# Cross-attention, grouped-query self-attention with rotary embedding, and top-2 mixture-of-experts layer

A Trainium2 kernel in raw Bass, and a series of changes to it. Each change is traced through the code, then its result is given.

The kernel handles 1024 tokens as `NP` = 8 tiles of 128 rows, and runs a first attention against a context, a causal grouped-query attention, and a routed feed-forward of eight experts. Each of the five engines has its own program, and named semaphores alone order them; sums that need precision are built from a rounded high part and its remainder. While the first attention runs, GPSIMD loads the next weights in parts, ScalarE rounds them and GPSIMD forms the remainders. Routing scatters token rows into per-expert regions of 8 blocks in DRAM, and VectorE builds a table `tab` giving every one of the `N_SLOTS` = 23 slots its weight buffer, load counts and block. The expert phase walks the slots with two row buffers `xs` and two expert weight buffers.

## The inputs

The reference program's inputs, by name, type and shape:

~~~text
x: float32 [16, 64, 256]
ctx_2048: float32 [16, 64, 256]
itok_B_779_1933: int32 [16]
L0_ffn_ln_w: float32 [256]
L0_ffn_ff_ln_w: float32 [256]
L0_ffn_wq: float32 [256, 2048]
L0_ffn_wk: float32 [256, 512]
L0_ffn_wv: float32 [256, 512]
L0_ffn_wo: float32 [2048, 256]
L0_ffn_gate_w: float32 [256, 8]
L0_ffn_w1: float32 [8, 256, 896]
L0_ffn_w3: float32 [8, 256, 896]
L0_ffn_w2: float32 [8, 896, 256]
~~~

## The kernel

This version passes the check below. Parts that the changes do not touch are left out, as marked.

~~~python
from contextlib import ExitStack
import math
import concourse.bass as bass
from concourse import mybir
F32 = mybir.dt.float32
F32R = mybir.dt.float32r
I32 = mybir.dt.int32
ALU = mybir.AluOpType
ACT = mybir.ActivationFunctionType
AX = mybir.AxisListType
U32 = mybir.dt.uint32
P = 128
B, S, D = 16, 64, 256
NP = B // 2
AH, AD = 8, 8
J, HH = 4, 2
TERMS = 3
KR = 1 + TERMS * AD
H, KVH, HD = 16, 4, 128
KT = D // P
GROUPS = H // KVH + 1
QKV = (H + 2 * KVH) * HD
B_SCALE = 1.0 / math.sqrt(HD)
MASKED = -1e30
LOADS_B = 10 + NP
E, FF = 8, 896
FT = FF // P
FA = 512
TA = FA // P
TOKENS = B * S
N_SLOTS = 2 * TOKENS // P + E - 1
REGION = TOKENS // P
BLOCKS = (E + 1) * REGION
CONSTS = dict(expert=(E,), region_row=(E,), steps=(E, REGION - 1), upto=(E, E), slot=(N_SLOTS,),
              per_expert=(3, E - 1), start=(4, N_SLOTS), store=(2, N_SLOTS))
R_STEPS = 11
EARLY = NP - 2
TABLE_STEPS = 18
ZEROED = 11 + 2 * J
A_SCALE = 1.0 / (math.sqrt(64) * math.log(20))
EPS = 1e-5
# ... lines 42 to 60 left out
RING_H, RING_L, RING_P, RING_O, RING_T, RING_USES = 0, 1, 2, 6, 10, 15
def ring_at(t, use):
    return 1 + GROUPS + RING_USES * t + use
def ahead(p, b, k):
    return p + (b + k) // 2, (b + k) % 2
def pixart_layer(nc, x, ctx_in, k_length, ln_w, ff_ln_w, wq, wk, wv, wo, gate_w, w1, w3, w2,
                 ident, upper, rope, causal, consts, out):
    ctx = ExitStack()
    with ctx:
        def sb(name, shape, dt=F32):
            return ctx.enter_context(nc.sbuf_tensor(name, shape, dt))
        def sem(name):
            return ctx.enter_context(nc.semaphore(name))
# ... lines 74 to 76 left out
        qk_dram = nc.dram_tensor("qk_split", [3, B, HH, J, AD, TERMS, D], F32, kind="Internal").ap()
        xg_dram = nc.dram_tensor("expert_rows", [BLOCKS * P, D], F32, kind="Internal").ap()
# ... lines 79 to 140 left out
        def tmp(name, shape, dt=F32):
            return stage.enter_context(nc.sbuf_tensor(name, shape, dt))
# ... lines 143 to 202 left out
        psum = ctx.enter_context(nc.psum_tensor("psum", [P, 8, 512], F32))
# ... lines 204 to 228 left out
        lg_ok, pos_ok, routed, sent, total_ok, table_ok, e21_ok = (sem(n) for n in (
            "lg_ok", "pos_ok", "routed", "sent", "total_ok", "table_ok", "e21_ok"))
        ld_e = [sem(f"ld_e{i}") for i in range(2)]
        xt_ok, xst_ok, hid_ok, silu_ok, g_ok, gt_ok, gts_ok, y_ok, ys_ok = (sem(n) for n in (
            "xt_ok", "xst_ok", "hid_ok", "silu_ok", "g_ok", "gt_ok", "gts_ok", "y_ok", "ys_ok"))
        ld_xs = [sem(f"ld_xs{i}") for i in range(2)]
        wr_y = [sem(f"wr_y{i}") for i in range(2)]
        got = [sem(f"got{t}") for t in range(NP)]
        ld_wq, whi_ok, wlo_ok, hlo_ok = (sem(n) for n in ("ld_wq", "whi_ok", "wlo_ok", "hlo_ok"))
        wlo_kv, stores_ok = sem("wlo_kv"), sem("stores_ok")
        mix_ok, placed, gates_ok, seen_ok = sem("mix_ok"), sem("placed"), sem("gates_ok"), sem("seen_ok")
        ld_x, ld_ctx, ld_c, ld_k = sem("ld_x"), sem("ld_ctx"), sem("ld_c"), sem("ld_k")
        zeroed = sem("zeroed")
        stats, veps_ok, rstd_ok, qn_ok = sem("stats"), sem("veps_ok"), sem("rstd_ok"), sem("qn_ok")
        qhi_ok, qlo_ok, khi_ok, klo_ok = sem("qhi_ok"), sem("qlo_ok"), sem("khi_ok"), sem("klo_ok")
        klen_ok, klog_ok, s_ok = sem("klen_ok"), sem("klog_ok"), sem("s_ok")
        vt_ps, vt_ok = sem("vt_ps"), sem("vt_ok")
        wr_q, wr_k = ([sem(f"{n}{i}") for i in range(2)] for n in ("wr_q", "wr_k"))
        ld_q = [sem(f"ld_q{i}") for i in range(2)]
# ... lines 248 to 252 left out
        ot_ok, x1_ok, wr_out = sem("ot_ok"), sem("x1_ok"), sem("wr_out")
        def write_term(queue, w, t, src, tiles, done):
            for b in range(2):
                dst = qk_dram[w].rearrange("(p b) h j d t c -> b t (h j d) p c", b=2)[b, t]
                queue.dma_start(dst[:, tiles, :], src[b * S:(b + 1) * S, tiles, :].bitcast(F32)).then_inc(done, 16)
        block = ctx.enter_context(nc.Block())
        @block.sync
        def _(sp):
# ... lines 261 to 264 left out
                with nc.allow_non_contiguous_dma(reason="16 lengths"):
                    sp.dma_start(klen_i[b * S:(b + 1) * S, :], src).then_inc(ld_k, 16)
            sp.dma_start(idn[:], ident).then_inc(ld_c, 16)
            first = slice(0, 2)
            sp.wait_ge(khi_ok, 1)
            write_term(sp, 2, 0, k_hi, first, wr_k[0])
            write_term(sp, 2, 1, k_hi, first, wr_k[0])
            sp.wait_ge(qhi_ok, 1)
            write_term(sp, 1, 0, q_hi, first, wr_q[0])
            write_term(sp, 1, 2, q_hi, first, wr_q[0])
            sp.wait_ge(klo_ok, 1)
            write_term(sp, 2, 2, k_lo, first, wr_k[0])
            sp.wait_ge(qlo_ok, 1)
            write_term(sp, 1, 1, q_lo, first, wr_q[0])
            sp.wait_ge(zeroed, ZEROED)
            sp.wait_ge(wr_k[0], 2 * TERMS * 16)
            sp.wait_ge(wr_q[0], 2 * TERMS * 16)
            def load_q(p, b):
                n = 2 * p + b
                for j in range(J):
                    src = qk_dram[1, bass.ds(n, 1), :, j].rearrange("o h d t c -> (o d t) h c")
                    sp.dma_start(q_b[b][32 * j + 1:32 * j + KR, :, :].bitcast(F32), src).then_inc(ld_q[b], 16)
            def load_k(p, b, dst, done):
                n = 2 * p + b
                for j in range(J):
                    src = qk_dram[2, bass.ds(n, 1), :, j].rearrange("o h d t c -> (o d t) h c")
# ... lines 291 to 295 left out
            def load_tile(p):
                for b in range(2):
                    n = 2 * p + b
                    sp.wait_ge(s1_ok, 4 * n + 4)
                    sp.wait_ge(zeroed, ZEROED)
                    load_k(p + 1, b, k_1, ld_k1)
                    sp.wait_ge(qm_ok, n + 1)
                    sp.wait_ge(qhi_ok, 1)
                    load_q(p + 1, b)
                    sp.wait_ge(s2_ok, 8 * (n + 1))
                    sp.wait_ge(qlo_ok, 1)
                    load_k(p + 1, b, k_2, ld_k2)
            load_tile(0)
            sp.wait_ge(wr_k[1], 2 * TERMS * 16)
            sp.wait_ge(wr_q[1], 2 * TERMS * 16)
            with sp.Fori(1, NP - 1) as p:
                load_tile(p)
            sp.wait_ge(cleared, 16 * NP)
            sp.wait_ge(sent, 2 * NP * 16)
            sp.wait_ge(table_ok, TABLE_STEPS)
            def slot_block(s):
                return sp.value_load(tab[0:1, 3, s], min_val=0, max_val=BLOCKS - 1)
            def load_rows(i, b, block):
                sp.dma_start(xs[b][:].rearrange("p (o d) -> p o d", o=1),
                             xg_blocks[:, bass.ds(block, 1), :]).then_inc(ld_xs[b], 16)
            def store_rows(i, b, block):
                sp.wait_ge(ys_ok, 2 * i + b + 1)
                if b == 0:
                    sp.wait_ge(cleared, 16 * NP)
                else:
                    sp.wait_ge(zeroed, ZEROED)
                sp.dma_start(xg_blocks[:, bass.ds(block, 1), :],
                             y_s[b][:].rearrange("p (o d) -> p o d", o=1)).then_inc(wr_y[b], 16)
            for b in range(2):
                load_rows(0, b, slot_block(slice(b, b + 1)))
            with sp.Fori(0, (N_SLOTS - 3) // 2) as i:
                for b in range(2):
                    s = 2 * i + b
                    following = slot_block(bass.ds(s + 2, 1))
                    this = slot_block(bass.ds(s, 1))
                    sp.wait_ge(xt_ok, s + 1)
                    load_rows(i + 1, b, following)
                    store_rows(i, b, this)
            for s in range(N_SLOTS - 3, N_SLOTS):
# ... lines 340 to 349 left out
                sp.wait_ge(wr_y[b], (N_SLOTS + 1 - b) // 2 * 16)
        @block.gpsimd
        def _(pool):
            nc.gpsimd.memset(zeros[:], 0.0).then_inc(filled, 1)
            nc.gpsimd.memset(mhalf[:], -0.5).then_inc(filled, 1)
            nc.gpsimd.memset(ones[:], 1.0).then_inc(filled, 1)
            nc.gpsimd.memset(seen[:], 0.0).then_inc(filled, 1)
            for i in range(2):
                nc.gpsimd.memset(q_b[i][:].bitcast(F32), 0.0).then_inc(zeroed, 1)
                nc.gpsimd.memset(k_1[i][:].bitcast(F32), 0.0).then_inc(zeroed, 1)
            nc.gpsimd.memset(k_2[0][:].bitcast(F32), 0.0).then_inc(zeroed, 1)
            pool.wait_ge(veps_ok, 1)
            pool.wait_ge(filled, 4)
            nc.gpsimd.tensor_tensor(rstd[:], veps[:], mhalf[:], ALU.pow).then_inc(rstd_ok, 1)
            nc.gpsimd.memset(v_t[:], 1.0).then_inc(zeroed, 1)
            nc.gpsimd.memset(k_2[1][:].bitcast(F32), 0.0).then_inc(zeroed, 1)
            for i in range(2):
                nc.gpsimd.memset(negmax[i][:], 0.0).then_inc(zeroed, 1)
                nc.gpsimd.memset(v_b[i][:], 0.0).then_inc(zeroed, 1)
            pool.wait_ge(zeroed, 11)
            for i in range(2):
                for j in range(J):
                    nc.gpsimd.memset(k_2[i][32 * j:32 * j + 1, :, j, :].bitcast(F32), 1.0).then_inc(zeroed, 1)
            pool.wait_ge(zeroed, ZEROED)
            pool.wait_ge(vt_ok, 8)
            def take_values(p, b, first=False):
                n = 2 * p + b
                if not first:
                    pool.wait_ge(pv_ok, n - 1)
                pool.wait_ge(zeroed, ZEROED)
                nc.gpsimd.tensor_copy(v_b[b][:, :, :, 0:AD + 1],
                                      v_t[:, :, bass.ds(n, 1), :, :].rearrange("p a o h d -> p a (o h) d")).then_inc(vb_ok, 1)
            take_values(0, 0, True)
            take_values(0, 1, True)
            pool.wait_ge(filled, 1)
            def load_part(p):
                heads = bass.ds(p * (H // NP) * HD, H // NP * HD)
                pool.dma_start(raw_q, wq.rearrange("(k p) n -> p k n", p=P)[:, :, heads]).then_inc(ld_wq, 16)
                heads = bass.ds(p * (H // NP), H // NP)
                pool.dma_start(wo_s[:, heads, :], wo.rearrange("(h p) n -> p h n", p=P)[:, heads, :]).then_inc(ld_w, 16)
            def clear_part(p):
                pool.dma_start(xg_blocks[:, bass.ds(p * (BLOCKS // NP), BLOCKS // NP), :],
                              zeros[:].rearrange("p (o d) -> p o d", o=1).broadcast_to([P, BLOCKS // NP, D])).then_inc(cleared, 16)
# ... lines 393 to 398 left out
            for dst, src in (
                    (gw[:], gate_w.rearrange("(k p) n -> p k n", p=P)),
                    (ffw[:], ff_ln_w.rearrange("(o d) -> o d", o=1).broadcast_to([P, D])),
                    (cos_sin[:], rope), (mask[:], causal), (upp[:], upper), (cst[:], consts)):
                pool.dma_start(dst, src).then_inc(ld_w, 16)
            with nc.allow_non_contiguous_dma(reason="256 weights, one per partition and tile"):
                for k in range(KT):
                    pool.dma_start(lnw[:, k:k + 1], ln_w.rearrange("(k p o) -> k p o", p=P, o=1)[k]).then_inc(ld_w, 16)
            pool.wait_ge(wr_k[1], 2 * TERMS * 16)
            pool.wait_ge(wr_q[1], 2 * TERMS * 16)
            for i, w in enumerate((wk, wv)):
                pool.dma_start(raw_kv[:, :, 512 * i:512 * i + 512], w.rearrange("(k p) n -> p k n", p=P)).then_inc(ld_w, 16)
            def part_of(w, p):
                return w[:, :, bass.ds(p * (H // NP) * HD, H // NP * HD)]
            def rest_of_part(p):
                pool.wait_ge(whi_ok, p + 1)
                pool.wait_ge(filled, 4)
                nc.gpsimd.tensor_tensor(part_of(wqkv_lo, p), raw_q, part_of(wqkv_hi, p).bitcast(F32),
                                        ALU.subtract).then_inc(wlo_ok, 1)
            def next_part(p):
                rest_of_part(p - 1)
                pool.wait_ge(wlo_ok, p)
                load_part(p)
            load_part(0)
            for b in range(2):
                take_values(1, b)
            with pool.Fori(2, NP - 1) as p:
                take_values(p, 0)
                next_part(p - 1)
                take_values(p, 1)
                clear_part(p)
            take_values(NP - 1, 0)
            def layernorm_roots(tiles, group):
                pool.wait_ge(var_ok, group)
                nc.gpsimd.tensor_tensor(rstd_b[:, tiles], var_b[:, tiles], mhalf[:, tiles], ALU.pow).then_inc(rstdb_ok, 1)
            def rms_roots(tiles, group):
                pool.wait_ge(msv_ok, group)
                nc.gpsimd.tensor_tensor(rms_b[:, tiles], msv_b[:, tiles], mhalf[:, tiles], ALU.pow).then_inc(rms_ok, 1)
            layernorm_roots(slice(0, EARLY), 1)
            next_part(NP - 2)
            take_values(NP - 1, 1)
            clear_part(NP - 1)
            next_part(NP - 1)
            rms_roots(slice(0, EARLY), 1)
            rest_of_part(NP - 1)
            for p in range(2):
                clear_part(p)
            pool.wait_ge(ot_ok, NP)
            nc.gpsimd.memset(pr[:], 0.0).then_inc(pr_zero, 1)
            layernorm_roots(slice(EARLY, NP), 2)
            def load_expert(e):
                i = e % 2
                for m, w in enumerate((w1, w3)):
                    pool.dma_start(w13[:, i, :, m, :], w[e].rearrange("(k p) f -> p k f", p=P)).then_inc(ld_e[i], 16)
                pool.dma_start(w2_s[:, i, :, :], w2[e].rearrange("(f p) d -> p f d", p=P)).then_inc(ld_e[i], 16)
            def add_rope(t, c):
                pool.wait_ge(rope_mul, 3 * (GROUPS * t + c + 1))
                heads = slice(4 * c, 4 * c + 4)
                nc.gpsimd.tensor_tensor(rc[:, heads, :], rc[:, heads, :], rs[:, c % 2], ALU.add).then_inc(rope_ok, 1)
            def send(t):
                pool.wait_ge(cleared, 16 * NP)
                pool.wait_ge(routed, R_STEPS * (t + 1))
                nc.gpsimd.tensor_tensor(seen[:], seen[:], chosen[:], ALU.add).then_inc(seen_ok, 1)
                for i in range(2):
                    nc.gpsimd.indirect_dma_start(
                        xg_dram, bass.IndirectOffsetOnAxis(dest[:, i:i + 1], 0), h2_b[:], None).then_inc(sent, 16)
            def inverse_root(t):
                pool.wait_ge(msv2_ok, t + 1)
                nc.gpsimd.tensor_tensor(rms2[:], msv2[:], mhalf[:, 0:1], ALU.pow).then_inc(rms2_ok, 1)
            def step(t):
                fixed = isinstance(t, int)
                if not fixed or t > 0:
                    inverse_root(t - 1)
                if not fixed or t < NP - 1:
                    for c in range(GROUPS):
                        add_rope(t + 1, c)
                if not fixed or t > 0:
                    send(t - 1)
            for c in range(GROUPS):
                add_rope(0, c)
            rms_roots(slice(EARLY, NP), 2)
            step(0)
            load_expert(0)
            load_expert(1)
            with pool.Fori(1, NP - 1) as t:
                step(t)
            step(NP - 1)
            inverse_root(NP - 1)
            send(NP - 1)
            pool.wait_ge(table_ok, TABLE_STEPS)
            for e in range(2, E):
                done = pool.value_load(ends_i[0:1, e - 2:e - 1], min_val=1, max_val=N_SLOTS)
                pool.wait_ge(y_ok, done)
                nc.gpsimd.tensor_tensor(freed[:, e:e + 1], ones[:, 0:1], ones[:, 0:1], ALU.mult)
                load_expert(e)
            pool.wait_ge(stores_ok, 4)
            for b in range(2):
                done = pool.value_load(stores[0:1, b:b + 1], min_val=16, max_val=(N_SLOTS + 1) // 2 * 16)
# ... lines 497 to 503 left out
        def _(act):
            act.wait_ge(klen_ok, 1)
            nc.scalar.activation(klog[:], klen[:], ACT.Ln).then_inc(klog_ok, 1)
            act.wait_ge(ld_ctx, 16)
            nc.scalar.activation(k_hi[:], ctx_all[:], ACT.Copy).then_inc(khi_ok, 1)
            act.wait_ge(qn_ok, NP)
            nc.scalar.activation(q_hi[:], qn[:], ACT.Copy).then_inc(qhi_ok, 1)
            for g in range(4):
                act.wait_ge(vt_ps, g + 1)
                act.wait_ge(zeroed, ZEROED)
                for half in range(2):
                    nc.scalar.copy(
# ... lines 516 to 535 left out
            def part_of(w, p):
                return w[:, :, bass.ds(p * (H // NP) * HD, H // NP * HD)]
            def round_part(p):
                act.wait_ge(ld_wq, 16 * (p + 1))
                act.wait_ge(filled, 4)
                nc.scalar.activation(part_of(wqkv_hi, p), raw_q, ACT.Copy).then_inc(whi_ok, 1)
            act.wait_ge(wr_k[1], 2 * TERMS * 16)
            act.wait_ge(wr_q[1], 2 * TERMS * 16)
            with act.Fori(1, NP) as p:
                for b in range(2):
# ... lines 546 to 548 left out
            def squares(tiles):
                for t in tiles:
                    act.wait_ge(xr_ok, t + 1)
                    if t:
                        act.wait_ge(sq_ok, t)
                    nc.scalar.activation(sq[:], xr_all[:, t, :], ACT.Square, accum_out=ms_b[:, t:t + 1]).then_inc(sq_ok, 1)
# ... lines 555 to 557 left out
            round_part(NP - 1)
            act.wait_ge(ld_w, LOADS_B * 16)
            def take_h(t, at, last_inc=1):
                act.wait_ge(ring_ok, at + 1)
                for k in range(KT):
                    i = nc.scalar.activation(h_hi[:, k, :], ps_ring[0][:, P * k:P * k + P], ACT.Copy,
                                             scale=lnw[:, k:k + 1])
                i.then_inc(ring_free, last_inc)
            def take_proj(t, c):
                act.wait_ge(proj_ok, (GROUPS + 1) * t + c + 1)
                nc.scalar.copy(raw[:, 4 * c:4 * c + 4, :].rearrange("p h d -> p (h d)"),
                               ps_proj[c % 2]).then_inc(proj_free, 1)
# ... lines 570 to 579 left out
            def step(t):
                fixed = isinstance(t, int)
                first, last = fixed and t == 0, fixed and t == NP - 1
                if not last:
                    take_h(t + 1, ring_at(t, RING_H), 2 if first else 1)
                if not first:
                    square(t - 1)
                for half in range(2):
                    if not last:
                        take_proj(t + 1, half)
                    heads = slice(half * H // 2, (half + 1) * H // 2)
                    act.wait_ge(sub_ok, 2 * t + half + 1)
                    nc.scalar.activation(sc[:, heads, :], sc[:, heads, :], ACT.Exp).then_inc(exps_ok, 1)
                if not last:
                    for c in range(2, 4):
                        take_proj(t + 1, c)
                if not first:
                    take_h2(ring_at(t, RING_L) - (1 if last else 0), RING_L % 3, 2 if last else 1)
                if not last:
                    take_proj(t + 1, 4)
                for i in range(4):
                    take_heads(pr_t, i, ring_at(t, RING_P + i), (RING_P + i) % 3)
                for i in range(4):
                    take_heads(o_t, i, ring_at(t, RING_O + i), (RING_O + i) % 3)
                if not last:
                    take_v(t + 1)
                    for i in range(GROUPS):
                        take_heads(qk_t, i, ring_at(t, RING_T + i), (RING_T + i) % 3)
            def square(t):
                act.wait_ge(x2_ok, t + 1)
                nc.scalar.activation(sq[:], x2[:], ACT.Square, accum_out=ms2[:]).then_inc(sq2_ok, 1)
            take_h(0, 0)
            nc.scalar.activation(wqkv_hi[:, :, H * HD:], raw_kv, ACT.Copy).then_inc(whi_ok, 1)
            for c in range(GROUPS):
                take_proj(0, c)
            squares(range(EARLY, NP))
            take_v(0)
            for i in range(GROUPS):
                take_heads(qk_t, i, 1 + i, (1 + i) % 3)
            step(0)
            with act.Fori(1, NP - 1) as t:
                step(t)
            step(NP - 1)
            square(NP - 1)
            take_h2(ring_at(NP - 1, RING_T), RING_T % 3)
            act.wait_ge(table_ok, 1)
            nc.scalar.activation(e21[:], d21[:], ACT.Exp).then_inc(e21_ok, 1)
            def take_xt(s):
# ... lines 628 to 638 left out
            def slot(s, last=False):
                silu(s, 1)
                take_gt(s, 0)
                if not last:
                    take_xt(s + 1)
                take_gt(s, 1)
                if not last:
                    silu(s + 1, 0)
            take_xt(0)
            silu(0, 0)
            with act.Fori(0, N_SLOTS - 1) as s:
                slot(s)
            slot(N_SLOTS - 1, last=True)
        @block.vector
        def _(dve):
            dve.wait_ge(ld_x, 16)
            for p in range(NP):
                nc.vector.bn_stats(st[:, p, :], x_all[:, p, :]).then_inc(stats, 1)
            dve.wait_ge(stats, NP)
            for p in range(NP):
                nc.vector.bn_aggr(mv[:, p, :], st[:, p, :]).then_inc(stats, 1)
            dve.wait_ge(stats, 2 * NP)
            nc.vector.tensor_scalar(veps[:], mv[:, :, 1], EPS, None, ALU.add).then_inc(veps_ok, 1)
            dve.wait_ge(ld_k, 32)
            nc.vector.tensor_copy(klen[:], klen_i[:]).then_inc(klen_ok, 1)
            dve.wait_ge(rstd_ok, 1)
            dve.wait_ge(klog_ok, 1)
            nc.vector.scalar_tensor_tensor(out=rstd_s[:], in0=klog[:], scalar=A_SCALE, in1=rstd[:],
                                           op0=ALU.mult, op1=ALU.mult).then_inc(s_ok, 1)
            dve.wait_ge(s_ok, 1)
            for p in range(NP):
                nc.vector.tensor_scalar(qn[:, p, :], x_all[:, p, :], mv[:, p, 0:1], rstd_s[:, p:p + 1],
                                        ALU.subtract, ALU.mult).then_inc(qn_ok, 1)
            dve.wait_ge(khi_ok, 1)
            dve.wait_ge(ld_ctx, 16)
            nc.vector.tensor_tensor(k_lo[:], ctx_all[:], k_hi[:].bitcast(F32), ALU.subtract).then_inc(klo_ok, 1)
            dve.wait_ge(qhi_ok, 1)
            dve.wait_ge(qn_ok, NP)
            nc.vector.tensor_tensor(q_lo, qn[:], q_hi[:].bitcast(F32), ALU.subtract).then_inc(qlo_ok, 1)
            def maxima(p, b, c, first):
                n = 2 * p + b
# ... lines 680 to 707 left out
            def step(p, b):
                n = 2 * p + b
                fixed = isinstance(n, int)
                if not fixed or n < B:
                    with_max(p, b)
                for c in range(4):
                    if not fixed or n + 1 < B:
                        maxima(*ahead(p, b, 1), c, fixed and n + 1 < 2)
                    if c == 1 and (not fixed or n >= 2):
                        normalise(p - 1, b, first=fixed and n == 2)
                if b == 1 and (not fixed or n >= 3):
                    add_x(p - 1)
            dve.wait_ge(zeroed, ZEROED)
            for c in range(4):
                maxima(0, 0, c, True)
# ... lines 723 to 727 left out
            def row_stats(tiles):
                done = 2 * tiles.start
                dve.wait_ge(x1_ok, tiles.stop)
                for t in tiles:
                    nc.vector.bn_stats(st_b[:, t, :], x_all[:, t, :]).then_inc(bst_ok, 1)
                dve.wait_ge(bst_ok, done + len(tiles))
                for t in tiles:
                    nc.vector.bn_aggr(mv_b[:, t, :], st_b[:, t, :]).then_inc(bst_ok, 1)
                dve.wait_ge(bst_ok, done + 2 * len(tiles))
                cols = slice(tiles.start, tiles.stop)
                nc.vector.tensor_scalar(var_b[:, cols], mv_b[:, cols, 1], EPS, None, ALU.add).then_inc(var_ok, 1)
            def centre(tiles, group):
                dve.wait_ge(rstdb_ok, group)
                for t in tiles:
                    nc.vector.tensor_scalar(xr_all[:, t, :], x_all[:, t, :], mv_b[:, t, 0:1], rstd_b[:, t:t + 1],
                                            ALU.subtract, ALU.mult).then_inc(xr_ok, 1)
            def mean_squares(tiles):
                dve.wait_ge(sq_ok, tiles.stop)
# ... lines 746 to 756 left out
            def rows(a, t):
                return a[:, bass.ds(t, 1), :].rearrange("p o d -> p (o d)")
            def norm_rows(t):
                if not isinstance(t, int) or t > 0:
                    dve.wait_ge(proj_ok, (GROUPS + 1) * (t - 1) + 1)
                    dve.wait_ge(zeroed, ZEROED)
                nc.vector.tensor_tensor(h_b[:], rows(xr_all, t), rms_b[:, bass.ds(t, 1)].broadcast_to([P, D]),
                                        ALU.mult).then_inc(hb_ok, 1)
            def rest_of_rows(t, at):
                dve.wait_ge(ring_free, at + 1)
                for k in range(KT):
                    nc.vector.scalar_tensor_tensor(
                        out=h_lo[:, k, :], in0=ps_ring[0][:, P * k:P * k + P], scalar=lnw[:, k:k + 1],
                        in1=h_hi[:, k, :].bitcast(F32), op0=ALU.mult, op1=ALU.subtract).then_inc(hlo_ok, 1)
# ... lines 771 to 784 left out
            def mask_scores(t, half):
# ... lines 786 to 795 left out
                nc.vector.tensor_tensor(
                    sc_half, sc_half, per_head(smax, half).rearrange("p (h o) -> p h o", o=1).broadcast_to([P, H // 2, S]),
                    ALU.subtract).then_inc(sub_ok, 1)
            def probabilities(t, half):
                n = 2 * t + half + 1
# ... lines 801 to 811 left out
            def choose(t):
# ... lines 813 to 821 left out
                nc.vector.tensor_copy(ixf[:], ix[:, 0:2]).then_inc(routed, 1)
                dve.wait_ge(zeroed, ZEROED)
                nc.vector.tensor_copy(rows(top_all, t), top2[:]).then_inc(placed, 1)
                after(5)
# ... lines 826 to 832 left out
            def place(t):
# ... lines 834 to 845 left out
                nc.vector.tensor_copy(dest[:], dest_f[:]).then_inc(routed, 1)
                dve.wait_ge(zeroed, ZEROED)
                nc.vector.tensor_copy(rows(dest_all, t), dest_f[:]).then_inc(placed, 1)
            def add_residual(t):
                dve.wait_ge(wo_ok, t + 1)
                dve.wait_ge(zeroed, ZEROED)
                nc.vector.tensor_tensor(x2[:], ps_wo, rows(xr_all, t), ALU.add).then_inc(x2_ok, 1)
                dve.wait_ge(x2_ok, t + 1)
                dve.wait_ge(zeroed, ZEROED)
                nc.vector.tensor_tensor(rows(x_all, t), rows(x_all, t), x2[:], ALU.add).then_inc(sum_ok, 1)
            def second_variance(t):
# ... lines 857 to 864 left out
            def step(t):
                fixed = isinstance(t, int)
                first, last = fixed and t == 0, fixed and t == NP - 1
                if not last:
                    rest_of_rows(t + 1, ring_at(t, RING_H))
                if not first:
                    second_variance(t - 1)
                mask_scores(t, 0)
                mask_scores(t, 1)
                probabilities(t, 0)
                if not first:
                    second_norm(t - 1)
                probabilities(t, 1)
                if not last:
                    rope_products(t + 1, 0)
                    rope_products(t + 1, 1)
                    rope_products(t + 1, 2)
                    rope_products(t + 1, 3)
                if not first:
                    choose(t - 1)
                if not last:
                    rope_products(t + 1, 4)
                if not first:
                    place(t - 1)
                if not fixed or t + 2 < NP:
                    norm_rows(t + 2)
                add_residual(t)
            norm_rows(0)
            rest_of_rows(0, 0)
            dve.wait_ge(whi_ok, NP + 1)
            nc.vector.tensor_tensor(wqkv_lo[:, :, H * HD:], raw_kv, wqkv_hi[:, :, H * HD:].bitcast(F32),
                                    ALU.subtract).then_inc(wlo_kv, 1)
            norm_rows(1)
            row_stats(range(EARLY, NP))
            dve.wait_ge(ld_w, LOADS_B * 16)
            rope_products(0, 0)
            rope_products(0, 1)
            centre(range(EARLY, NP), 2)
            for c in range(2, GROUPS):
                rope_products(0, c)
            mean_squares(range(EARLY, NP))
            dve.wait_ge(pr_zero, 1)
            step(0)
            step(1)
# ... lines 909 to 918 left out
            def after(i):
                dve.wait_ge(table_ok, i)
            dve.wait_ge(routed, R_STEPS * NP)
            nc.vector.tensor_tensor(d21[:], top_all[:, :, 1], top_all[:, :, 0], ALU.subtract).then_inc(table_ok, 1)
            dve.wait_ge(total_ok, 1)
            nc.vector.tensor_copy(tot[:], ps_pos).then_inc(table_ok, 1)
            after(2)
            nc.vector.tensor_tensor(over[:], tot[:].rearrange("p (e o) -> p e o", o=1).broadcast_to([P, E, REGION - 1]),
                                    cview("steps", "p (e j) -> p e j", e=E), ALU.is_gt).then_inc(table_ok, 1)
            after(3)
            nc.vector.tensor_reduce(n_tiles[:], over[:], AX.X, ALU.add).then_inc(table_ok, 1)
            after(4)
            nc.vector.tensor_scalar(n_tiles[:], n_tiles[:], 1.0, None, ALU.add).then_inc(table_ok, 1)
            nc.vector.tensor_copy(weigh[:, 0:3, :], cview("per_expert", "p (r e) -> p r e", r=3)).then_inc(table_ok, 1)
            after(5)
            nc.vector.tensor_tensor(upto_s[:], n_tiles[:].rearrange("p (o e) -> p o e", o=1).broadcast_to([P, E, E]),
                                    cview("upto", "p (a e) -> p a e", a=E), ALU.mult).then_inc(table_ok, 1)
            nc.vector.tensor_scalar(weigh[:, 3, :], n_tiles[:, 0:E - 1], -1.0, float(REGION),
                                    ALU.mult, ALU.add).then_inc(table_ok, 1)
            after(7)
            nc.vector.tensor_reduce(ends[:], upto_s[:], AX.X, ALU.add).then_inc(table_ok, 1)
            after(9)
            nc.vector.tensor_copy(ends_i[:], ends[:]).then_inc(table_ok, 1)
            nc.vector.tensor_tensor(
                past[:], cview("slot", "p (s o) -> p s o", o=1).broadcast_to([P, N_SLOTS, E - 1]),
                ends[:, 0:E - 1].rearrange("p (o e) -> p o e", o=1).broadcast_to([P, N_SLOTS, E - 1]),
                ALU.is_ge).then_inc(table_ok, 1)
            after(11)
            for r in range(4):
                nc.vector.tensor_tensor(pastw[:, r], past[:], weigh[:, r:r + 1, :].broadcast_to([P, N_SLOTS, E - 1]),
                                        ALU.mult).then_inc(table_ok, 1)
            after(15)
            nc.vector.tensor_reduce(tab_f[:], pastw[:], AX.X, ALU.add).then_inc(table_ok, 1)
            after(16)
            nc.vector.tensor_tensor(tab_f[:], tab_f[:], cview("start", "p (r s) -> p r s", r=4), ALU.add).then_inc(table_ok, 1)
            after(17)
            nc.vector.tensor_copy(tab[:], tab_f[:]).then_inc(table_ok, 1)
            nc.vector.tensor_tensor(
                used[:], ends[:, E - 1:E].rearrange("p (o e) -> p o e", o=1).broadcast_to([P, 2, N_SLOTS]),
                cview("slot", "p (o s) -> p o s", o=1).broadcast_to([P, 2, N_SLOTS]), ALU.is_gt).then_inc(stores_ok, 1)
            dve.wait_ge(stores_ok, 1)
            nc.vector.tensor_tensor(used[:], used[:], cview("store", "p (b s) -> p b s", b=2), ALU.mult).then_inc(stores_ok, 1)
            dve.wait_ge(stores_ok, 2)
            nc.vector.tensor_reduce(stores_f[:], used[:], AX.X, ALU.add).then_inc(stores_ok, 1)
            dve.wait_ge(stores_ok, 3)
            nc.vector.tensor_copy(stores[:], stores_f[:]).then_inc(stores_ok, 1)
            dve.wait_ge(e21_ok, 1)
            nc.vector.tensor_scalar(den[:], e21[:], 1.0, None, ALU.add).then_inc(gates_ok, 1)
# ... lines 967 to 981 left out
            def slot(i, b):
                products(2 * i + b, 1)
                if not isinstance(i, int) or 2 * i + b + 1 < N_SLOTS:
                    products(2 * i + b + 1, 0)
                take_y(i, b)
# ... lines 987 to 1003 left out
        def _(pe):
# ... lines 1005 to 1081 left out
            def step(p, b):
                n = 2 * p + b
                fixed = isinstance(n, int)
                if not fixed or n < B:
                    max_rows(p, b, fixed and n < 4)
                for c in range(4):
                    if not fixed or n + 1 < B:
                        scores_q(*ahead(p, b, 1), c)
                    if not fixed or 1 <= n <= B:
                        values(*ahead(p, b, -1), c)
                    if not fixed or n < B:
                        scores_k(p, b, 2 * c, fixed and n == 0)
                        scores_k(p, b, 2 * c + 1, fixed and n == 0)
                    if c == 0 and (not fixed or n >= 2):
                        columns(p - 1, b)
                if b == 1 and (not fixed or n >= 3):
                    back_rows(p - 1)
# ... lines 1099 to 1112 left out
            def rows_t(t, at, inc=1):
                pe.wait_ge(hb_ok, t + 1)
                use_ring(at)
                for k in range(KT):
                    i = nc.tensor.transpose(ps_ring[0][:, P * k:P * k + P], h_b[:, P * k:P * k + P], idn[:])
                i.then_inc(ring_ok, inc)
            def project(t, c):
                n = (GROUPS + 1) * t + c
                if c == 0:
                    pe.wait_ge(hlo_ok, KT * (t + 1))
                if not isinstance(n, int) or n >= 2:
                    pe.wait_ge(proj_free, n - 1)
                cols = slice(512 * c, 512 * c + 512)
                terms = [(h, w[:, k, cols], k) for k in range(KT)
                         for h, w in ((h_hi, wqkv_hi), (h_hi, wqkv_lo), (h_lo, wqkv_hi))]
                for m, (h, w, k) in enumerate(terms):
                    i = nc.tensor.matmul(ps_proj[c % 2], h[:, k, :], w, start=m == 0, stop=m == len(terms) - 1)
                i.then_inc(proj_ok, 1)
# ... lines 1131 to 1184 left out
            def step(t):
                fixed = isinstance(t, int)
                first, last = fixed and t == 0, fixed and t == NP - 1
                if not last:
                    rows_t(t + 1, ring_at(t, RING_H), 2 if first else 1)
                scores(t)
                if not last:
                    for c in range(4):
                        project(t + 1, c)
                if not first:
                    h2_rows(t - 1, ring_at(t, RING_L), RING_L % 3, 2 if last else 1)
                if not last:
                    project(t + 1, 4)
                if not first:
                    logits(ring_at(t, RING_L))
                if not last:
                    project(t + 1, GROUPS)
                attend(t)
                if not first:
                    positions(t - 1)
                if not last:
                    for c in range(GROUPS):
                        heads_t(t + 1, c, ring_at(t, RING_T + c), (RING_T + c) % 3)
                project_out(t)
            pe.wait_ge(ld_w, LOADS_B * 16)
            pe.wait_ge(filled, 4)
            rows_t(0, 0)
            pe.wait_ge(wlo_ok, NP)
            for c in range(GROUPS + 1):
                if c == 4:
                    pe.wait_ge(wlo_kv, 1)
                project(0, c)
            for c in range(GROUPS):
                heads_t(0, c, 1 + c, (1 + c) % 3)
            step(0)
            with pe.Fori(1, NP - 1) as t:
                step(t)
            step(NP - 1)
            h2_rows(NP - 1, ring_at(NP - 1, RING_T), RING_T % 3)
# ... lines 1224 to 1227 left out
            def slot_value(r, s, least, most):
                return pe.value_load(tab[0:1, r, s], min_val=least, max_val=most)
            def x_t(i, b):
                pe.wait_ge(ld_xs[b], 16 * (i + 1))
                for k in range(KT):
                    m = nc.tensor.transpose(ps_xt[:, P * k:P * k + P], xs[b][:, P * k:P * k + P], idn[:])
                m.then_inc(xt_ok, 1)
            def hidden(s, part, buf, ms=(0, 1)):
                n = FA if part == 0 else FF - FA
                for m in ms:
# ... lines 1238 to 1241 left out
                    i.then_inc(hid_ok, 1)
            def slot_values(at):
                return [slot_value(0, at, 0, 1)] + [slot_value(1 + i, at, 48, 48 * E // 2) for i in range(2)]
            def hidden_a(s, buf, due):
                for i in range(2):
                    pe.wait_ge(ld_e[i], due[i])
                pe.wait_ge(xst_ok, s + 1)
                hidden(s, 0, buf)
            def g_transposed(s, part):
# ... lines 1251 to 1255 left out
                i.then_inc(gt_ok, 1)
            def outputs(s, part, buf, first=False):
                pe.wait_ge(gts_ok, 2 * s + part + 1)
                if part == 0 and not first:
                    pe.wait_ge(ys_ok, s)
                pe.wait_ge(zeroed, ZEROED)
                for f in (range(0, TA) if part == 0 else range(TA, FT)):
                    i = nc.tensor.matmul(ps_y, g_t[:, f, :],
                                         w2_s[:, bass.ds(buf, 1), f, :].rearrange("p o d -> p (o d)"),
                                         start=f == 0, stop=f == FT - 1)
                if part == 1:
                    i.then_inc(y_ok, 1)
            def slot(i, b):
                s = 2 * i + b
                fixed = isinstance(s, int)
                last = fixed and s == N_SLOTS - 1
                at, following = (slice(s, s + 1), slice(s + 1, s + 2)) if fixed else (bass.ds(s, 1), bass.ds(s + 1, 1))
                buf = slot_value(0, at, 0, 1)
                if not last:
                    next_buf, *due = slot_values(following)
                hidden(s, 1, buf, (0,))
                g_transposed(s, 0)
                hidden(s, 1, buf, (1,))
                if not last:
                    x_t(*ahead(i, b, 1))
                outputs(s, 0, buf, fixed and s == 0)
                g_transposed(s, 1)
                if not last:
                    hidden_a(s + 1, next_buf, due)
                outputs(s, 1, buf)
            pe.wait_ge(table_ok, TABLE_STEPS)
            x_t(0, 0)
            buf, *due = slot_values(slice(0, 1))
            hidden_a(0, buf, due)
            slot(0, 0)
            slot(0, 1)
            with pe.Fori(1, N_SLOTS // 2) as i:
                for b in range(2):
                    slot(i, b)
            slot(N_SLOTS // 2, 0)
def kernel(**inputs):
    import numpy as np
    import concourse.bacc as bacc
# ... lines 1299 to 1301 left out
    def given(name, a):
        a = np.ascontiguousarray(a)
        arrays[f"in_{name}"] = a
        return nc.dram_tensor(f"in_{name}", a.shape, mybir.dt.from_np(a.dtype), kind="ExternalInput").ap()
    out = nc.dram_tensor("out_0", (B, S, D), F32, kind="ExternalOutput").ap()
# ... lines 1307 to 1323 left out
~~~

## The check

Each version is built for the chip and then run in the instruction-level simulator with its race detector on. The run must end, and the outputs must be finite and agree with the reference within bounds. A version can fail by a data race (a PSUM bank conflict among them), a semaphore race, a deadlock, NaN or inf, wrong values, a read of memory that it has not written, or a refusal by the build. The simulator fills memory that was never written with NaN and refuses most reads of bytes that still belong to an earlier tile.

## Change 1, to the kernel above

~~~diff
--- before.py
+++ after.py
@@ -235,7 +235,7 @@
         wr_y = [sem(f"wr_y{i}") for i in range(2)]
         got = [sem(f"got{t}") for t in range(NP)]
         ld_wq, whi_ok, wlo_ok, hlo_ok = (sem(n) for n in ("ld_wq", "whi_ok", "wlo_ok", "hlo_ok"))
-        wlo_kv, stores_ok = sem("wlo_kv"), sem("stores_ok")
+        ld_kv, whi_kv, wlo_kv, stores_ok = (sem(n) for n in ("ld_kv", "whi_kv", "wlo_kv", "stores_ok"))
         mix_ok, placed, gates_ok, seen_ok = sem("mix_ok"), sem("placed"), sem("gates_ok"), sem("seen_ok")
         ld_x, ld_ctx, ld_c, ld_k = sem("ld_x"), sem("ld_ctx"), sem("ld_c"), sem("ld_k")
         zeroed = sem("zeroed")
@@ -312,7 +312,6 @@
                 load_tile(p)
             sp.wait_ge(cleared, 16 * NP)
             sp.wait_ge(sent, 2 * NP * 16)
-            sp.wait_ge(table_ok, TABLE_STEPS)
             def slot_block(s):
                 return sp.value_load(tab[0:1, 3, s], min_val=0, max_val=BLOCKS - 1)
             def load_rows(i, b, block):
@@ -326,8 +325,9 @@
                     sp.wait_ge(zeroed, ZEROED)
                 sp.dma_start(xg_blocks[:, bass.ds(block, 1), :],
                              y_s[b][:].rearrange("p (o d) -> p o d", o=1)).then_inc(wr_y[b], 16)
-            for b in range(2):
-                load_rows(0, b, slot_block(slice(b, b + 1)))
+            load_rows(0, 0, 0)
+            sp.wait_ge(table_ok, TABLE_STEPS)
+            load_rows(0, 1, slot_block(slice(1, 2)))
             with sp.Fori(0, (N_SLOTS - 3) // 2) as i:
                 for b in range(2):
                     s = 2 * i + b
@@ -407,7 +407,7 @@
             pool.wait_ge(wr_k[1], 2 * TERMS * 16)
             pool.wait_ge(wr_q[1], 2 * TERMS * 16)
             for i, w in enumerate((wk, wv)):
-                pool.dma_start(raw_kv[:, :, 512 * i:512 * i + 512], w.rearrange("(k p) n -> p k n", p=P)).then_inc(ld_w, 16)
+                pool.dma_start(raw_kv[:, :, 512 * i:512 * i + 512], w.rearrange("(k p) n -> p k n", p=P)).then_inc(ld_kv, 16)
             def part_of(w, p):
                 return w[:, :, bass.ds(p * (H // NP) * HD, H // NP * HD)]
             def rest_of_part(p):
@@ -422,6 +422,11 @@
             load_part(0)
             for b in range(2):
                 take_values(1, b)
+            pool.wait_ge(ld_kv, 2 * 16)
+            nc.gpsimd.tensor_copy(wqkv_hi[:, :, H * HD:], raw_kv).then_inc(whi_kv, 1)
+            pool.wait_ge(whi_kv, 1)
+            nc.gpsimd.tensor_tensor(wqkv_lo[:, :, H * HD:], raw_kv, wqkv_hi[:, :, H * HD:].bitcast(F32),
+                                    ALU.subtract).then_inc(wlo_kv, 1)
             with pool.Fori(2, NP - 1) as p:
                 take_values(p, 0)
                 next_part(p - 1)
@@ -441,10 +446,7 @@
             next_part(NP - 1)
             rms_roots(slice(0, EARLY), 1)
             rest_of_part(NP - 1)
-            for p in range(2):
-                clear_part(p)
             pool.wait_ge(ot_ok, NP)
-            nc.gpsimd.memset(pr[:], 0.0).then_inc(pr_zero, 1)
             layernorm_roots(slice(EARLY, NP), 2)
             def load_expert(e):
                 i = e % 2
@@ -476,7 +478,10 @@
                     send(t - 1)
             for c in range(GROUPS):
                 add_rope(0, c)
+            nc.gpsimd.memset(pr[:], 0.0).then_inc(pr_zero, 1)
             rms_roots(slice(EARLY, NP), 2)
+            for p in range(2):
+                clear_part(p)
             step(0)
             load_expert(0)
             load_expert(1)
@@ -609,7 +614,6 @@
                 act.wait_ge(x2_ok, t + 1)
                 nc.scalar.activation(sq[:], x2[:], ACT.Square, accum_out=ms2[:]).then_inc(sq2_ok, 1)
             take_h(0, 0)
-            nc.scalar.activation(wqkv_hi[:, :, H * HD:], raw_kv, ACT.Copy).then_inc(whi_ok, 1)
             for c in range(GROUPS):
                 take_proj(0, c)
             squares(range(EARLY, NP))
@@ -891,9 +895,6 @@
                 add_residual(t)
             norm_rows(0)
             rest_of_rows(0, 0)
-            dve.wait_ge(whi_ok, NP + 1)
-            nc.vector.tensor_tensor(wqkv_lo[:, :, H * HD:], raw_kv, wqkv_hi[:, :, H * HD:].bitcast(F32),
-                                    ALU.subtract).then_inc(wlo_kv, 1)
             norm_rows(1)
             row_stats(range(EARLY, NP))
             dve.wait_ge(ld_w, LOADS_B * 16)
@@ -1209,9 +1210,10 @@
             pe.wait_ge(ld_w, LOADS_B * 16)
             pe.wait_ge(filled, 4)
             rows_t(0, 0)
-            pe.wait_ge(wlo_ok, NP)
             for c in range(GROUPS + 1):
-                if c == 4:
+                if c < 4:
+                    pe.wait_ge(wlo_ok, 2 * c + 2)
+                elif c == 4:
                     pe.wait_ge(wlo_kv, 1)
                 project(0, c)
             for c in range(GROUPS):
@@ -1283,10 +1285,9 @@
                 if not last:
                     hidden_a(s + 1, next_buf, due)
                 outputs(s, 1, buf)
+            x_t(0, 0)
+            hidden_a(0, 0, (48, 48))
             pe.wait_ge(table_ok, TABLE_STEPS)
-            x_t(0, 0)
-            buf, *due = slot_values(slice(0, 1))
-            hidden_a(0, buf, due)
             slot(0, 0)
             slot(0, 1)
             with pe.Fori(1, N_SLOTS // 2) as i:
~~~

The change moves the `wk`/`wv` loads to `ld_kv` and their split to GPSIMD, delays the `pr` memset and two `clear_part` calls, waits on `wlo_ok` per projection, and starts slot 0 before `table_ok`. Two things are to be checked: whether the increments left on `ld_w` reach `LOADS_B * 16`, and whether `wlo_ok` at `2 * c + 2` covers the columns that `project(0, c)` reads.

In the kernel above `ld_w` is raised by `wo_s` once per `load_part` (`NP` = 8), by six constant loads, by `lnw` for `KT` = 2 tiles, and by `wk` and `wv`. That is 18 transfers, and `LOADS_B = 10 + NP` is 18. The diff sends the last two to `ld_kv` and leaves `LOADS_B` as it is. `ld_w` ends at 16 × 16 = 256, and the waits ask for 288.

ScalarE parks at `act.wait_ge(ld_w, LOADS_B * 16)`, ahead of `take_h(0, 0)`. TensorE parks on the same count ahead of `rows_t(0, 0)`. VectorE then waits in `rest_of_rows(0, 0)` for `ring_free`, which `take_h` raises. GPSIMD has issued all 16 loads and waits for `var_ok` at 2, which comes from VectorE's later `row_stats(range(EARLY, NP))`. No engine has an `ld_w` transfer left to issue.

`load_part(p)` brings 256 columns and `project(0, c)` reads 512, which are parts 2c and 2c + 1. `rest_of_part` raises `wlo_ok` in part order, so `2 * c + 2` covers them. TensorE never gets that far.

Verdict: it deadlocks.

Result: the version deadlocked.

~~~text
DeadlockException: Deadlock detected!
simulate(): machine quiescent with 15 timeline(s) still parked — deadlock:
  The program has branches, so an instruction said to be still to come may never run.
  Core 0: ACT is stuck at I-1104 (EventSemaphore, just before kernel.py:568): ld_w (Sem100) is 256 and must be >= 288. Everything found on this core that adds to it has run; PL I-639 (DMACopy, kernel.py:389) is the last in program orde
~~~

## Change 2, to the kernel above

This one passes the check and is taken as given; some later changes start from it.

~~~diff
--- before.py
+++ after.py
@@ -22,7 +22,7 @@
 QKV = (H + 2 * KVH) * HD
 B_SCALE = 1.0 / math.sqrt(HD)
 MASKED = -1e30
-LOADS_B = 10 + NP
+LOADS_B = 8 + NP
 E, FF = 8, 896
 FT = FF // P
 FA = 512
@@ -235,7 +235,7 @@
         wr_y = [sem(f"wr_y{i}") for i in range(2)]
         got = [sem(f"got{t}") for t in range(NP)]
         ld_wq, whi_ok, wlo_ok, hlo_ok = (sem(n) for n in ("ld_wq", "whi_ok", "wlo_ok", "hlo_ok"))
-        wlo_kv, stores_ok = sem("wlo_kv"), sem("stores_ok")
+        ld_kv, whi_kv, wlo_kv, stores_ok = (sem(n) for n in ("ld_kv", "whi_kv", "wlo_kv", "stores_ok"))
         mix_ok, placed, gates_ok, seen_ok = sem("mix_ok"), sem("placed"), sem("gates_ok"), sem("seen_ok")
         ld_x, ld_ctx, ld_c, ld_k = sem("ld_x"), sem("ld_ctx"), sem("ld_c"), sem("ld_k")
         zeroed = sem("zeroed")
@@ -312,7 +312,6 @@
                 load_tile(p)
             sp.wait_ge(cleared, 16 * NP)
             sp.wait_ge(sent, 2 * NP * 16)
-            sp.wait_ge(table_ok, TABLE_STEPS)
             def slot_block(s):
                 return sp.value_load(tab[0:1, 3, s], min_val=0, max_val=BLOCKS - 1)
             def load_rows(i, b, block):
@@ -326,8 +325,9 @@
                     sp.wait_ge(zeroed, ZEROED)
                 sp.dma_start(xg_blocks[:, bass.ds(block, 1), :],
                              y_s[b][:].rearrange("p (o d) -> p o d", o=1)).then_inc(wr_y[b], 16)
-            for b in range(2):
-                load_rows(0, b, slot_block(slice(b, b + 1)))
+            load_rows(0, 0, 0)
+            sp.wait_ge(table_ok, TABLE_STEPS)
+            load_rows(0, 1, slot_block(slice(1, 2)))
             with sp.Fori(0, (N_SLOTS - 3) // 2) as i:
                 for b in range(2):
                     s = 2 * i + b
@@ -407,7 +407,7 @@
             pool.wait_ge(wr_k[1], 2 * TERMS * 16)
             pool.wait_ge(wr_q[1], 2 * TERMS * 16)
             for i, w in enumerate((wk, wv)):
-                pool.dma_start(raw_kv[:, :, 512 * i:512 * i + 512], w.rearrange("(k p) n -> p k n", p=P)).then_inc(ld_w, 16)
+                pool.dma_start(raw_kv[:, :, 512 * i:512 * i + 512], w.rearrange("(k p) n -> p k n", p=P)).then_inc(ld_kv, 16)
             def part_of(w, p):
                 return w[:, :, bass.ds(p * (H // NP) * HD, H // NP * HD)]
             def rest_of_part(p):
@@ -422,6 +422,11 @@
             load_part(0)
             for b in range(2):
                 take_values(1, b)
+            pool.wait_ge(ld_kv, 2 * 16)
+            nc.gpsimd.tensor_copy(wqkv_hi[:, :, H * HD:], raw_kv).then_inc(whi_kv, 1)
+            pool.wait_ge(whi_kv, 1)
+            nc.gpsimd.tensor_tensor(wqkv_lo[:, :, H * HD:], raw_kv, wqkv_hi[:, :, H * HD:].bitcast(F32),
+                                    ALU.subtract).then_inc(wlo_kv, 1)
             with pool.Fori(2, NP - 1) as p:
                 take_values(p, 0)
                 next_part(p - 1)
@@ -441,10 +446,7 @@
             next_part(NP - 1)
             rms_roots(slice(0, EARLY), 1)
             rest_of_part(NP - 1)
-            for p in range(2):
-                clear_part(p)
             pool.wait_ge(ot_ok, NP)
-            nc.gpsimd.memset(pr[:], 0.0).then_inc(pr_zero, 1)
             layernorm_roots(slice(EARLY, NP), 2)
             def load_expert(e):
                 i = e % 2
@@ -476,7 +478,10 @@
                     send(t - 1)
             for c in range(GROUPS):
                 add_rope(0, c)
+            nc.gpsimd.memset(pr[:], 0.0).then_inc(pr_zero, 1)
             rms_roots(slice(EARLY, NP), 2)
+            for p in range(2):
+                clear_part(p)
             step(0)
             load_expert(0)
             load_expert(1)
@@ -609,7 +614,6 @@
                 act.wait_ge(x2_ok, t + 1)
                 nc.scalar.activation(sq[:], x2[:], ACT.Square, accum_out=ms2[:]).then_inc(sq2_ok, 1)
             take_h(0, 0)
-            nc.scalar.activation(wqkv_hi[:, :, H * HD:], raw_kv, ACT.Copy).then_inc(whi_ok, 1)
             for c in range(GROUPS):
                 take_proj(0, c)
             squares(range(EARLY, NP))
@@ -891,9 +895,6 @@
                 add_residual(t)
             norm_rows(0)
             rest_of_rows(0, 0)
-            dve.wait_ge(whi_ok, NP + 1)
-            nc.vector.tensor_tensor(wqkv_lo[:, :, H * HD:], raw_kv, wqkv_hi[:, :, H * HD:].bitcast(F32),
-                                    ALU.subtract).then_inc(wlo_kv, 1)
             norm_rows(1)
             row_stats(range(EARLY, NP))
             dve.wait_ge(ld_w, LOADS_B * 16)
@@ -1209,9 +1210,10 @@
             pe.wait_ge(ld_w, LOADS_B * 16)
             pe.wait_ge(filled, 4)
             rows_t(0, 0)
-            pe.wait_ge(wlo_ok, NP)
             for c in range(GROUPS + 1):
-                if c == 4:
+                if c < 4:
+                    pe.wait_ge(wlo_ok, 2 * c + 2)
+                elif c == 4:
                     pe.wait_ge(wlo_kv, 1)
                 project(0, c)
             for c in range(GROUPS):
@@ -1283,10 +1285,9 @@
                 if not last:
                     hidden_a(s + 1, next_buf, due)
                 outputs(s, 1, buf)
+            x_t(0, 0)
+            hidden_a(0, 0, (48, 48))
             pe.wait_ge(table_ok, TABLE_STEPS)
-            x_t(0, 0)
-            buf, *due = slot_values(slice(0, 1))
-            hidden_a(0, buf, due)
             slot(0, 0)
             slot(0, 1)
             with pe.Fori(1, N_SLOTS // 2) as i:
~~~

## Change 3, on top of change 2

~~~diff
--- before.py
+++ after.py
@@ -312,6 +312,7 @@
                 load_tile(p)
             sp.wait_ge(cleared, 16 * NP)
             sp.wait_ge(sent, 2 * NP * 16)
+            sp.wait_ge(table_ok, TABLE_STEPS)
             def slot_block(s):
                 return sp.value_load(tab[0:1, 3, s], min_val=0, max_val=BLOCKS - 1)
             def load_rows(i, b, block):
@@ -325,9 +326,8 @@
                     sp.wait_ge(zeroed, ZEROED)
                 sp.dma_start(xg_blocks[:, bass.ds(block, 1), :],
                              y_s[b][:].rearrange("p (o d) -> p o d", o=1)).then_inc(wr_y[b], 16)
-            load_rows(0, 0, 0)
-            sp.wait_ge(table_ok, TABLE_STEPS)
-            load_rows(0, 1, slot_block(slice(1, 2)))
+            for b in range(2):
+                load_rows(0, b, slot_block(slice(b, b + 1)))
             with sp.Fori(0, (N_SLOTS - 3) // 2) as i:
                 for b in range(2):
                     s = 2 * i + b
~~~

The change makes the sync queue wait for `table_ok` before both first row loads and read both block numbers from `tab`, while TensorE still runs `x_t(0, 0)` and `hidden_a` before its own `table_ok` wait. Two things are to be checked: whether `table_ok` reaches `TABLE_STEPS` without anything TensorE issues after `x_t(0, 0)`, and whether the block read for slot 0 belongs to the expert in weight buffer 0.

`table_ok` rises by 1 in eighteen VectorE instructions, from `d21` to `tab`, and `TABLE_STEPS` is 18. They wait for `routed` at 88, `total_ok` and one another. In the kernel above TensorE waits for all 18 immediately before `x_t(0, 0)` and passes, so whatever those steps need from TensorE stands ahead of that point. Here `x_t(0, 0)` occupies the same point. The chain runs one way: eighteen steps, the sync queue's wait, the row load, `ld_xs[0]` at 16, `x_t(0, 0)`. No circle closes, and the transposes still follow the whole table.

`load_expert(e)` fills buffer `e % 2`, and expert 2 is loaded into buffer 0 only after `y_ok` reaches `ends_i[0]`, so slots below that number are expert 0's. `n_tiles` is a count plus 1.0, hence `ends` is at least 1 and slot 0 is below it.

At slot 0 `past` is 0 for every expert, so `tab` holds its unshifted start there, the first block of expert 0's region. `hidden_a(0, 0, (48, 48))` uses buffer 0 after expert 0's three loads of 16. Rows and weights belong together.

Verdict: it passes the check.

Result: the version passed the check.

## Change 4, on top of change 2

~~~diff
--- before.py
+++ after.py
@@ -1210,10 +1210,9 @@
             pe.wait_ge(ld_w, LOADS_B * 16)
             pe.wait_ge(filled, 4)
             rows_t(0, 0)
+            pe.wait_ge(wlo_ok, NP)
             for c in range(GROUPS + 1):
-                if c < 4:
-                    pe.wait_ge(wlo_ok, 2 * c + 2)
-                elif c == 4:
+                if c == 4:
                     pe.wait_ge(wlo_kv, 1)
                 project(0, c)
             for c in range(GROUPS):
@@ -1285,9 +1284,10 @@
                 if not last:
                     hidden_a(s + 1, next_buf, due)
                 outputs(s, 1, buf)
+            pe.wait_ge(table_ok, TABLE_STEPS)
             x_t(0, 0)
-            hidden_a(0, 0, (48, 48))
-            pe.wait_ge(table_ok, TABLE_STEPS)
+            buf, *due = slot_values(slice(0, 1))
+            hidden_a(0, buf, due)
             slot(0, 0)
             slot(0, 1)
             with pe.Fori(1, N_SLOTS // 2) as i:
~~~

The change makes TensorE wait for `wlo_ok` at `NP` before its first projection and for `table_ok` before slot 0, whose buffer and load counts it again reads from `tab`. Two things are to be checked: whether `wlo_ok` reaches `NP` without any work that waits for `project(0, 0)`, and whether `xs[0]`, loaded from block 0 before the table is done, holds the rows that `tab` names for slot 0.

GPSIMD raises `wlo_ok` once per `rest_of_part`: five times in `pool.Fori(2, NP - 1)`, through `next_part(1)` to `next_part(5)`, then in `next_part(6)`, `next_part(7)` and `rest_of_part(7)`. That makes 8. The `whi_ok` they need comes from `round_part` calls that ScalarE issues before `take_h(0, 0)`. The `rms_roots(slice(0, EARLY), 1)` that stands among these GPSIMD calls feeds `rms_b`, which `norm_rows(0)` needs before `rows_t(0, 0)`. GPSIMD's first wait that depends on a projection, `var_ok` at 2 in `layernorm_roots(slice(EARLY, NP), 2)`, stands after `rest_of_part(NP - 1)`. The count reaches `NP` with no projection done.

The sync queue loads block 0 into `xs[0]` after `cleared` 128 and `sent` 256, so block 0 is final. In `tab` a slot's block is its start value plus `REGION` minus `n_tiles` for every expert that `past` marks. `n_tiles` is a count plus 1.0, so `ends` is at least 1 and `past` is 0 at slot 0. What remains is the first block of expert 0's region, block 0, whatever the routing.

TensorE reads the buffer and load counts only after `table_ok` 18, and `x_t(0, 0)` still waits for `ld_xs[0]` at 16.

Verdict: it passes the check.

Result: the version passed the check.

## Change 5, to the kernel above

~~~diff
--- before.py
+++ after.py
@@ -312,7 +312,6 @@
                 load_tile(p)
             sp.wait_ge(cleared, 16 * NP)
             sp.wait_ge(sent, 2 * NP * 16)
-            sp.wait_ge(table_ok, TABLE_STEPS)
             def slot_block(s):
                 return sp.value_load(tab[0:1, 3, s], min_val=0, max_val=BLOCKS - 1)
             def load_rows(i, b, block):
~~~

The change removes the sync queue's wait for `table_ok` at `TABLE_STEPS` that stood before the first `slot_block` reads and row loads. Two things are to be checked: whether the remaining waits on `cleared` and `sent` order VectorE's write of `tab` before `slot_block` reads it, and whether the loads into `xs` follow every earlier use of those bytes without that wait.

`sent` is raised in `send(t)`: two scatters of 16 over 8 tiles make the 256 that the sync queue awaits. `send(7)` starts once `routed` reaches 88. VectorE's table chain starts at `dve.wait_ge(routed, R_STEPS * NP)`, the same 88, waits for `total_ok` too, and writes `tab` in its eighteenth step. The scatters and the table are two branches from one event. Neither `cleared` nor `sent` rises in the table branch, so no remaining wait places the write of `tab` before `slot_block`.

The Trainium skill's VectorE page gives about 150 fixed cycles per instruction, so eighteen take some 2.8 µs at 0.96 GHz before any element is counted. Its DMA page gives a transfer about 2 µs of fixed cost. By these figures the sync queue gets through first, and `sp.value_load(tab[0:1, 3, s], ...)` reads bytes of `tab` that nothing has written.

`slot_block(slice(b, b + 1))` is an argument of `load_rows`, so this read comes before the first transfer into `xs` is issued. The question about the `xs` bytes is not reached. On a chip the garbage entry could pick a wrong block.

Verdict: it reads memory that it has not written, or goes out of bounds.

Result: the version read memory that it had not written, or went out of bounds.

~~~text
RuntimeError: Attempt to read data for sbuf tensor tab (id: 54) accessed memory that's uninitialized
~~~
